# A change to a kernel

A Trainium2 kernel in raw Bass. Each change is traced through the code before it is run; then its result is given, and at the end why.

## The inputs

From the reference program:

~~~python
kernel_name = 'mk_macaron_d1_jaxref_r8_7b8864'
_drawn_inputs = setup_inputs
def setup_inputs(seed: int=0):
    np.random.seed(seed)
    _w = jnp.asarray
    def _L0_attn_setup():
        import jax, jax.numpy as jnp
        import numpy as np
        B, S, E, H, G = (2, 256, 256, 16, 4)
        D = E // H
        key = jax.random.key(seed)
        ks = jax.random.split(key, 7)
        scale = 1.0 / np.sqrt(E)
        x = jax.random.normal(ks[0], (B, S, E), dtype=jnp.float32)
        Wq = jax.random.normal(ks[1], (H, E, D), dtype=jnp.float32) * scale
        bq = jax.random.normal(ks[2], (H, D), dtype=jnp.float32) * 0.02
        Wk = jax.random.normal(ks[3], (G, E, D), dtype=jnp.float32) * scale
        bk = jax.random.normal(ks[4], (G, D), dtype=jnp.float32) * 0.02
        Wv = jax.random.normal(ks[5], (G, E, D), dtype=jnp.float32) * scale
        bv = jax.random.normal(ks[6], (G, D), dtype=jnp.float32) * 0.02
        return {'x': x, 'Wq': Wq, 'bq': bq, 'Wk': Wk, 'bk': bk, 'Wv': Wv, 'bv': bv}
    _L0_attn_in = _L0_attn_setup()
    def _L0_ffn_setup():
        import jax, jax.numpy as jnp
        import numpy as np
        H, I, E = (256, 512, 8)
        B, S = (2, 256)
        key = jax.random.key(seed)
        ks = jax.random.split(key, 5)
        scale = 0.02
        return {'hidden_states': jax.random.normal(ks[0], (B, S, H), dtype=jnp.float32), 'router_w': jax.random.normal(ks[1], (H, E), dtype=jnp.float32) * scale, 'gate_w': jax.random.normal(ks[2], (E, H, I), dtype=jnp.float32) * scale, 'up_w': jax.random.normal(ks[3], (E, H, I), dtype=jnp.float32) * scale, 'down_w': jax.random.normal(ks[4], (E, I, H), dtype=jnp.float32) * scale}
    _L0_ffn_in = _L0_ffn_setup()
    _d = {'L0_attn_x': _L0_attn_in['x'], 'L0_attn_Wq': _L0_attn_in['Wq'], 'L0_attn_bq': _L0_attn_in['bq'], 'L0_attn_Wk': _L0_attn_in['Wk'], 'L0_attn_bk': _L0_attn_in['bk'], 'L0_attn_Wv': _L0_attn_in['Wv'], 'L0_attn_bv': _L0_attn_in['bv'], 'L0_ffn_router_w': _L0_ffn_in['router_w'], 'L0_ffn_gate_w': _L0_ffn_in['gate_w'], 'L0_ffn_up_w': _L0_ffn_in['up_w'], 'L0_ffn_down_w': _L0_ffn_in['down_w']}
    _x0 = _d['L0_attn_x']
    _d['L0_attn_x'] = jax.random.normal(jax.random.fold_in(jax.random.key(seed), 1), (8, 256, 256), dtype=_x0.dtype)
    del _x0
    return _d
def setup_inputs(seed=0):
    import zlib
    import numpy as np
    out = dict(_drawn_inputs(seed))
    spreads = {}
    factors = {'L0_attn_bq': 8.0,
     'L0_attn_bk': 8.0,
     'L0_ffn_router_w': 4.376,
     'L0_ffn_gate_w': 4.08,
     'L0_ffn_up_w': 4.045,
     'L0_ffn_down_w': 4.043}
    for name, (base, spread) in spreads.items():
        noise = np.random.default_rng([zlib.crc32(name.encode()), seed]).standard_normal(out[name].shape)
        drawn = base * np.exp(spread * noise) if base else spread * noise
        out[name] = jnp.asarray(drawn.astype(out[name].dtype))
    for name, factor in factors.items():
        out[name] = (out[name] * factor).astype(out[name].dtype)
    return out
~~~

## The kernel

This version passes the check below. Parts that the changes do not touch are left out, as marked.

~~~python
from contextlib import ExitStack
import concourse.bass as bass
import numpy as np
from concourse import mybir
F32 = mybir.dt.float32
BF16 = mybir.dt.bfloat16
I32 = mybir.dt.int32
ALU = mybir.AluOpType
ACT = mybir.ActivationFunctionType
AX = mybir.AxisListType
P = 128
B, S, H = 8, 256, 256
T = B * S
NT = T // P
C = H // P
TB = S // P
NE, I = 8, 512
# ... lines 18 to 27 left out
WE = 3 * C * I
NH, NG, D = 16, 4, 16
HG = NH // NG
# ... lines 31 to 38 left out
WARM = 10
WARM_ARM = 8
WARM_REST = 6
DOUBLE = 5
FIRST_HALF = 2 * NG
AHEAD = NG + 3
SCORES = 3 * NG + 3
# ... lines 46 to 52 stand in the diff
FIRST_B = (6, 6)
FIRST = 5
STAGE = 8
SLOTS = 4
LOGIT_BANK = (3, 0, 0)
LOGIT_ROUNDS = ((0, 4), (4, 5), (5, 8))
SIDE = (0, 2)
SLOT_STEP = (5, 6)
FINAL = B - 1
# ... lines 62 to 70 stand in the diff
CONSTB = {"identb": P, "before": P, "ones": P, "iota": P, "toks": NT * 2, "mask": 2 * P}
CONSTB_AT = dict(zip(CONSTB, np.cumsum([0] + list(CONSTB.values())[:-1]).tolist()))
CONSTB_N = sum(CONSTB.values())
def split_partitions(a, n):
    (row, p), *cols = a.ap
    return bass.AP(a.tensor, a.offset, [[row * (p // n), n], [row, p // n], [1, int(np.prod([c for _, c in cols]))]])
def chunk(n):
# ... lines 78 to 120 left out
def macaron(nc, x, wq, bq, wkv, bk, bv, router, wall, constf, constb, onerow,
            out):
    with ExitStack() as ctx:
# ... lines 124 to 129 left out
        rows = dram("rows", (T, H))
        x2d = dram("x2d", (T, H))
        ffn_out = [x2d, out]
        W = sb("W", [P, NE * WE])
        xnrT = sb("xnrT", [P, C, S])
        wr = sb("wr", [P, C, NE])
        wrc = sb("wrc", [P, C, NE])
        wq_s = sb("wq_s", [P, C, NH * D])
        wkv_s = sb("wkv_s", [P, C, 2 * NG * D])
        bq_s = sb("bq_s", [P, 2])
# ... lines 140 to 178 left out
        JV = sb("JV", [P, 2 * 3 * S], BF16)
# ... lines 180 to 185 left out
        half = QB * NH * S // 2
        full = QB * (NH + NG) * S // 2
        shapes = (("xt", (NT, H)), ("q32", (NQB, 2, QW)), ("qr", (NQB, 2, QW)), ("qp", (2, 3, S)), ("xn", (2, TB, H)),
                  ("xnT", (2, C, S)), ("PT", (2, 3 * 512)))
# ... lines 190 to 202 left out
        avg = area[:, 0:P]
        zeros = PTf[:, 4 * I:5 * I]
        def part(at, *shape):
            n = int(np.prod(shape))
            names = "abc"[:len(shape)]
            v = area[:, at:at + n]
            if len(shape) > 1:
# ... lines 210 to 221 stand in the diff
        kp = JV[0:NG * D, 0:2 * 3 * S].rearrange("p (r k s) -> p r k s", r=2, k=3)
        Qs = area[:, 0:half].bitcast(BF16).rearrange("p (r h i n) -> p r h i n", r=QB, h=NH // 2, i=NQB)
        Ks = area[:, half:full].bitcast(BF16).rearrange("p (r h s) -> p r h s", r=QB, h=NG)
        V = sb("V", [P, VB, TB, NG, 2 * D])
        mxa = sb("mxa", [P, 2, NH // 2, NQB])
        nmx = sb("nmx", [P, NH // 2, NQB], BF16)
        mT = sb("mT", [NH // 2 * NQB, P], BF16)
# ... lines 229 to 231 left out
        OT = sb("OT", [P, 4, S])
        wide = xnrT[:].rearrange("p c s -> p (c s)")[:, 0:C * SLOTS * 32].rearrange("p (c q n) -> p c q n", c=C, q=SLOTS)
# ... lines 234 to 237 left out
        bank = [ctx.enter_context(nc.psum_tensor(f"bank{i}", [P, 512], F32)) for i in range(8)]
# ... lines 239 to 260 left out
        s_rs = [sem(f"s_rs{k}") for k in range(3)]
# ... lines 262 to 266 left out
        s_ls = sem("s_ls")
# ... lines 268 to 275 left out
        s_ia = [sem(f"s_ia{l}") for l in range(2)]
# ... lines 277 to 282 left out
        f_g = [[sem(f"f_g{l}_{i}") for i in range(XG)] for l in range(2)]
# ... lines 284 to 286 left out
        f_xs = [sem(f"f_xs{l}") for l in range(2)]
# ... lines 288 to 307 left out
        a_qs = [sem(f"a_qs{i}") for i in range(QB)]
# ... lines 309 to 313 left out
        a_mq = [sem(f"a_mq{i}") for i in range(QB)]
# ... lines 315 to 318 left out
        a_os = sem("a_os")
        a_ot = sem("a_ot")
# ... lines 321 to 337 left out
        def ln_stats(k, i, seen):
            t0, t1 = tiles(k, i)
            nc.vector.wait_ge(dve, seen[0])
            for t in range(t0, t1):
                nc.vector.bn_aggr(mv[:, t, :], bn[:, t, :]).then_inc(dve, 1)
            seen[0] += t1 - t0
            nc.vector.wait_ge(dve, seen[0])
            link(nc.vector.tensor_scalar(ve[:, t0:t1], mv[:, t0:t1, 1], EPS, None, ALU.add), seen)
            nc.vector.tensor_scalar(rs[:, t0:t1], ve[:, t0:t1].bitcast(I32), -0.5, RSQRT_MAGIC,
# ... lines 347 to 358 left out
        def newton(v, r, n, done, seen, steps=range(3)):
# ... lines 360 to 368 left out
        def newton_dve(v, r, n, done, seen, beside=()):
# ... lines 370 to 387 left out
        def ln_newton(k, i, seen, eng=nc.gpsimd):
            t0, t1 = tiles(k, i)
            v, r, n = ve[:, t0:t1], rsf[:, t0:t1], nw[:, t0:t1]
            eng.wait_ge(s_st[k], i + 1)
            if eng is nc.gpsimd:
                newton(v, r, n, s_rs[k], seen)
                return
            newton_dve(v, r, n, s_rs[k], seen)
        def of_round(a, b):
# ... lines 397 to 403 stand in the diff
        def round_tiles(b):
            if b == FINAL:
                return range(TB * (B - 2), NT)
            return ([TB * (b - 1) + i for i in range(TB)] if b >= 1 else []) + \
                   ([TB * (b + 5) + i for i in range(TB)] if b + 5 < B else [])
        def round_stats_next(b, seen):
            nc.vector.wait_ge(s_x[b + 5], 32)
            for t in range(TB * (b + 5), TB * (b + 6)):
                mark(nc.vector.bn_stats(bn[:, t, :], xt[:, t, :]), seen)
        def round_stats_done(b, seen):
            nc.vector.wait_ge(a_x3, PAIRS * B if b == FINAL else PAIRS * b)
            for t in range(TB * (b - 1), NT if b == FINAL else TB * b):
# ... lines 416 to 421 left out
        def aggregated(b):
            return sum(len(round_tiles(i)) for i in (*range(B - 1), FINAL) if i <= b)
# ... lines 424 to 433 left out
        def round_last(seen):
            round_stats(FINAL, seen)
            round_guess(FINAL, nc.vector, dve, seen)
            newton_dve(of_round(ve[:], FINAL), of_round(rsf, FINAL), of_round(nw[:], FINAL), s_rs[2], seen)
        def round_newton(b, seen, steps=range(3)):
            if 0 in steps:
                round_guess(b, nc.gpsimd, pool, seen)
            newton(of_round(ve[:], b), of_round(rsf, b), of_round(nw[:], b), s_rs[2], seen, steps)
# ... lines 442 to 444 left out
        def ln_apply(b, eng=nc.vector, which=range(TB)):
            done, n = (s_rs[1], 1 + (b >= 1) + (b >= 2)) if b < 5 else (s_rs[2], b - 4)
# ... lines 447 to 454 left out
        def ln_transpose(k, b, ps):
            if k == 0:
                nc.tensor.wait_ge(s_x[b], 16)
            elif k == 1:
                nc.tensor.wait_ge(s_xn, TB * (b + 1))
            else:
                nc.tensor.wait_ge(a_x3, PAIRS * (b + 1))
            src = xn[:, b % 2] if k == 1 else xt[:, TB * b:TB * b + TB]
            o = ps[:].rearrange("p (c s) -> p c s", c=C)
            for i in range(TB):
                for c in range(C):
                    last = nc.tensor.transpose(o[:, c, i * P:(i + 1) * P],
                                               src[:, i, c * P:(c + 1) * P], ident)
            last.then_inc(s_xp[k], 1)
        def ln_evacuate(k, b, ps):
            nc.scalar.wait_ge(s_xp[k], b + 1)
            dst = xnT[:, b % 2] if k < 2 else xnrT[:]
            nc.scalar.copy(dst, ps[:].rearrange("p (c s) -> p c s", c=C)).then_inc(s_xs[k], 1)
        def centre_pe():
# ... lines 474 to 476 left out
            for c in range(C):
                last = pe.matmul(bank[5][:, 0:NE], avg, wr[:, c, :], start=(c == 0), stop=(c == C - 1))
            last.then_inc(s_wc, 1)
        def centre_dve():
            v = nc.vector
            v.wait_ge(s_wc, 1)
            v.tensor_tensor(wrc[:], wr[:], bank[5][:, 0:NE].unsqueeze(1).to_broadcast([P, C, NE]),
# ... lines 484 to 493 left out
        def logits_first(b):
# ... lines 495 to 504 left out
            for c in range(C):
# ... lines 506 to 511 left out
        def logits_turn(i):
# ... lines 513 to 516 left out
            a.copy(turned[:, i % 2, 0:P], bank[LOGIT_BANK[i]][:, 0:P]).then_inc(s_lc, 1)
# ... lines 518 to 524 left out
        def logits(b, ps):
            pe = nc.tensor
            pe.wait_ge(s_xs[2], b + 1)
            for i in range(TB):
                for c in range(C):
                    last = pe.matmul(ps[:, i * NE:(i + 1) * NE], xnrT[:, c, i * P:(i + 1) * P],
                                     wrc[:, c, :], start=(c == 0), stop=(c == C - 1))
            last.then_inc(s_lp[1], 1)
        def logits_tiles(b, ps):
            pe = nc.tensor
            pe.wait_ge(s_xs[2], b + 1)
            for c in range(C):
# ... lines 537 to 541 left out
        def logits_tiles_copy(b, ps):
            a = nc.scalar
            a.wait_ge(s_lt, B + b + 1)
            a.copy(xnrT[:, 0, 0:P], ps[:, 0:P]).then_inc(s_lc, 1)
        def logits_tiles_pick(b, ps):
            pe = nc.tensor
            pe.wait_ge(s_lc, len(LOGIT_ROUNDS) + b + 1)
            pe.matmul(ps[:, S:S + TB * NE], xnrT[:, 0, 0:P], cst("pick")[:, 0:TB * NE],
                      start=True, stop=True).then_inc(s_lp[1], 1)
        def logits_copy(b, ps):
            a = nc.scalar
            a.wait_ge(s_lp[1], b + 1)
            a.copy(lg[:, TB * b:TB * b + TB], ps[:, 0:TB * NE].rearrange("p (t e) -> p t e", e=NE)).then_inc(s_ls, 1)
        def route_scale(l, phase):
            v = nc.vector
            t0, t1 = PHASE_TILES[phase]
            if l == 0:
                v.wait_ge(s_lp[0], 2 + phase)
                v.wait_ge(s_rs[0], phase + 1)
# ... lines 561 to 567 stand in the diff
        def route_exp(l, phase):
            a = nc.scalar
            t0, t1 = PHASE_TILES[phase]
            a.wait_ge(s_sg[l], phase + 1)
            a.activation(sg[:, t0:t1], sg[:, t0:t1], ACT.Exp, scale=-1.0).then_inc(s_ex[l], 1)
        def rows_written(eng, phase):
            if phase == 0:
                eng.wait_ge(s_rowa, 16 * BA)
            else:
                eng.wait_ge(s_rowb, 16 * (B - BA))
        def write_rows(eng, b):
            eng.wait_ge(a_x3, PAIRS * (b + 1))
            eng.dma_start(rows[S * b:S * b + S, :].rearrange("(t p) f -> p t f", p=P),
                          xt[:, TB * b:TB * b + TB, :]).then_inc(s_rowa if b < BA else s_rowb, 16)
        def route_choice(l, phase, seen, parts=(0, 1, 2)):
            v = nc.vector
            t0, t1 = PHASE_TILES[phase]
            n = t1 - t0
            sgt, eqt, pmt, payt, prt, valst = (a[:, t0:t1] for a in (sg, eq, pm, pay, pr, vals))
            mxt = payt[:, :, 0]
            desc = cst("desc").unsqueeze(1).to_broadcast([P, n, NE])
            if 0 in parts:
                mark(v.tensor_copy(payt[:, :, 1], mv[:, t0:t1, 0]), seen)
                mark(v.tensor_copy(payt[:, :, 2], rsf[:, t0:t1]), seen)
                v.wait_ge(s_ex[l], phase + 1)
# ... lines 593 to 595 left out
            if 1 in parts:
# ... lines 597 to 599 left out
                v.tensor_tensor(oh[:, t0:t1], desc, pmt.unsqueeze(2).to_broadcast([P, n, NE]),
                                ALU.is_equal).then_inc(s_oh[l], 1)
            if 2 in parts:
                mark(v.tensor_copy(valst[:, :, 0:2], cstb("toks").rearrange("p (t k) -> p t k", k=2)[:, t0:t1]), seen)
# ... lines 604 to 625 left out
        def slots(l, phase, seen, ps):
            v = nc.vector
            j0, n = ((0, NE), (NE, NSB))[phase]
            done = (s_ia, s_ib)[phase][l]
            v.wait_ge((s_sa, s_sb)[phase][l], 1)
            link(v.tensor_copy(sl[:, :, 0:n], ps[:, 0:NV * n].rearrange("p (k j) -> p k j", k=NV)), seen)
            link(v.scalar_tensor_tensor(out=tf[:, 0:n], in0=sl[:, 0, 0:n], scalar=float(PAD), in1=sl[:, 1, 0:n],
                                        op0=ALU.add, op1=ALU.add), seen)
            v.tensor_scalar(gidx[:, j0:j0 + n], tf[:, 0:n], float((TA * P, T)[phase] - 1), None,
                            ALU.min).then_inc(done, 1)
            v.tensor_copy(sidx[:, j0:j0 + n], tf[:, 0:n]).then_inc(done, 1)
            msj = ms[:, :, j0:j0 + n]
            link(v.tensor_tensor(msj, sl[:, 2:5, 0:n], sl[:, 5:8, 0:n], ALU.add), seen)
            link(v.tensor_tensor(msj, msj, sl[:, 8:11, 0:n], ALU.add), seen)
            if phase == 0:
                mark(v.tensor_copy(na[:, 0, :], ps[:, NV * NE:NV * NE + NE]), seen)
            link(v.tensor_scalar(msj[:, 0], msj[:, 0], 0.5, None, ALU.mult), seen)
# ... lines 643 to 728 left out
        def warm(n=WARM, ps=bank[3]):
            for i in range(n):
                nc.tensor.matmul(ps[:], identb, cb[:, 0:4 * P], start=True, stop=True)
# ... lines 732 to 783 left out
        def gather(l, j):
            table = (x, rows)[l]
            if l == 1 and j < NE:
                table = rows[0:TA * P]
            gather_from(table, xg[:, j % XG, :], tile_of(j), f_g[l][j % XG])
# ... lines 789 to 796 left out
        def scattered(l, n):
# ... lines 798 to 800 left out
            if n < 2 * NE + NO:
                p.wait_ge(f_g[l][n % XG], 16 * (n // XG + 1))
        def further_pool(l, j, used):
# ... lines 804 to 809 left out
            with p.If(used > j - NP):
                if j + 1 < 2 * NE + NO:
                    gather(l, j + 1)
                further_pool(l, j + 1, used)
# ... lines 814 to 826 left out
        def first_further_pool(j, used):
# ... lines 828 to 831 left out
            with p.If(used > j - NP):
                p.wait_ge(f_o[0], j - 1)
                scatter(0, j - 2)
                if j + 1 < 2 * NE + NO:
                    gather(0, j + 1)
                first_further_pool(j + 1, used)
            with p.Else():
                closing_pool(j)
        def zero_rows(p):
            p.memset(zeros, 0.0).then_inc(s_const, 1)
            p.wait_ge(s_const, 4)
            p.wait_ge(s_x[B - 1], 16)
            p.dma_start(x2d[0:S, :].rearrange("(t p) f -> p t f", p=P),
# ... lines 845 to 854 stand in the diff
            for j in range(1, NP - 1 if l == 0 else NP):
                if j == FIRST_B[l]:
                    p.wait_ge(s_ib[l], 2)
                    if l == 1:
                        rows_written(p, 1)
                    gather(l, ahead)
                    ahead += 1
# ... lines 862 to 865 left out
                if FIRST + j - 1 < NE:
                    gather(l, FIRST + j - 1)
                if FIRST_B[l] <= j:
                    for n in range(ahead, min(ahead + 1 + (j > FIRST_B[l]), j + XG, NP + 1)):
                        gather(l, n)
# ... lines 871 to 873 left out
                    p.wait_ge(s_sb[l], 1)
                    load_group(j - STAGE)
            used = tiles_over(p, l)
            if l == 0:
                first_further_pool(NP, used)
            else:
                further_pool(l, NP, used)
# ... lines 881 to 893 stand in the diff
            pe = nc.tensor
            k = mixed_before(n)
            pe.wait_ge(f_h[l], n + 1)
            if k >= 1:
                pe.wait_ge(f_hs[l], k)
            for i in range(IC):
                last = pe.transpose(bank[4][:, i * P:(i + 1) * P], hh[:, n % 2, i * P:(i + 1) * P], ident)
            last.then_inc(f_hp[l], 1)
        def ffn_gate_up(l, j, off):
            pe = nc.tensor
            pe.wait_ge(f_xs[l], j + 1)
# ... lines 905 to 907 left out
            for m, done in ((0, f_gp), (1, f_up)):
                ps = bank[2 * m + j % 2]
                for c in range(C):
                    w = (m * C + c) * I
                    if j == MIX:
                        for q in range(NQ):
                            last = pe.matmul(ps[SUB * q:SUB * q + SUB, :], xT[:, j % 2, c, SUB * q:SUB * q + SUB],
                                             stage[:, q, w:w + I], start=(c == 0), stop=(c == C - 1),
                                             tile_position=(0, SUB * q))
# ... lines 917 to 922 stand in the diff
                            w = off + (m * C + c) * I + i * P
                            last = pe.matmul(ps[:, i * P:(i + 1) * P], W[:, w:w + P], xT[:, j % 2, c, :],
                                             start=(c == 0), stop=(c == C - 1))
                last.then_inc(done[l], 1)
        def down_sum(n):
            return bank[7 if n >= DOUBLE and n % 2 else 6][:, 0:H]
        def ffn_down(l, n, off):
# ... lines 930 to 937 left out
            for i in range(IC):
                at = 2 * C * I + i * H
                if n == MIX:
                    for q in range(NQ):
                        last = pe.matmul(y[SUB * q:SUB * q + SUB, :], hT[:, n % 2, i, SUB * q:SUB * q + SUB],
                                         stage[:, q, at:at + H], start=(i == 0), stop=(i == IC - 1),
                                         tile_position=(0, SUB * q))
                else:
                    last = pe.matmul(y, hT[:, n % 2, i, :],
                                     W[:, bass.ds(off + at, H)] if mixed(n) else W[:, off + at:off + at + H],
                                     start=(i == 0), stop=(i == IC - 1))
            last.then_inc(f_y[l], 1)
        def further_pe(l, j, used, off):
# ... lines 951 to 954 left out
            with pe.If(used <= j - NP):
# ... lines 956 to 958 left out
            with pe.Else():
# ... lines 960 to 965 left out
                further_pe(l, j + 1, used, at_j)
# ... lines 967 to 974 left out
                rest_pe(j - 1, False)
        def ffn_pe(l):
            pe = nc.tensor
            offs = [(tile_of(j) % NE) * WE for j in range(NP)]
            for j in range(NP):
                if j == 0:
                    ffn_transpose(l, 0)
# ... lines 982 to 988 stand in the diff
                if j == MIX:
                    pe.wait_ge(s_sw, 16 * NQ * (l + 1))
                if j == MIX + 1:
                    ffn_transpose_hidden(l, MIX)
                ffn_gate_up(l, j, offs[j])
                if j + 1 < NP:
                    ffn_transpose(l, j + 1)
# ... lines 996 to 1002 left out
                    ffn_down(l, j - 1, offs[j - 1])
                if j == MIX - 2:
                    used = tiles_over(pe, l)
            further_pe(l, NP, used, offs[NP - 1])
        def ffn_act(l):
            a = nc.scalar
            def copy_tile(n):
# ... lines 1010 to 1016 stand in the diff
                a.copy(hT[:, n % 2], bank[4][:].rearrange("p (i s) -> p i s", i=IC)).then_inc(f_hs[l], 1)
            def gate(n):
                a.wait_ge(f_gp[l], n + 1)
                if n >= 2:
                    a.wait_ge(f_h[l], n - 1)
                a.activation(sil[:, n % 2, :], bank[n % 2][:], ACT.Silu).then_inc(f_si[l], 1)
            def further(n, used):
# ... lines 1024 to 1026 left out
                with a.If(used > n - NP):
# ... lines 1028 to 1031 left out
                    further(n + 1, used)
                if mixed(n - 1):
                    with a.Else():
                        copy_hidden(n - 1)
            for j in range(NP):
                if j == 0:
                    copy_tile(0)
# ... lines 1039 to 1048 stand in the diff
                    logits_copy(B - 1, bank[7])
                if l == 1 and j == 1:
                    route_exp(1, 1)
            further(NP, tiles_over(a, l))
        def normalise(l, n):
            v = nc.vector
            v.wait_ge(f_g[l][n % XG], 16 * (n // XG + 1))
            if n >= 2:
                v.wait_ge(f_xp[l], n - 1)
            t = tile_of(n)
            v.tensor_scalar(xs[:, n % 2, :], xg[:, n % XG, :], ms[:, 1, t:t + 1], ms[:, 2, t:t + 1],
                            ALU.subtract, ALU.mult).then_inc(f_xl[l], 1)
        def ffn_dve(l, seen):
            v = nc.vector
            def finish(n):
# ... lines 1064 to 1067 left out
                v.scalar_tensor_tensor(out=ob[:, n % OB, :], in0=down_sum(n),
                                       scalar=ms[:, 0, t:t + 1], in1=xg[:, n % XG, :],
                                       op0=ALU.mult, op1=ALU.add).then_inc(f_o[l], 1)
            def hidden(n):
# ... lines 1072 to 1081 left out
                v.tensor_tensor(out, sil[:, n % 2, :], bank[2 + n % 2][:], ALU.mult).then_inc(f_h[l], 1)
            def further(n, used):
# ... lines 1084 to 1088 left out
                with v.If(used > n - NP):
                    hidden(n - 1)
                    finish(n - 2)
                    normalise(l, n)
                    if l == 0:
                        owners(n)
                    further(n + 1, used)
                with v.Else():
                    hidden(n - 1)
                    finish(n - 2)
                    finish(n - 1)
# ... lines 1100 to 1106 stand in the diff
                    route_scale(1, 1)
                if ahead < j < NP - 1:
                    normalise(l, j + 1)
                if l == 0 and j >= NP - 2:
                    owners(j)
                if j == NP - 1:
                    further(NP, tiles_over(v, l))
                    return
                hidden(j)
                if j < ahead:
                    normalise(l, j + 2)
# ... lines 1118 to 1131 left out
                if j == SLOT_STEP[l]:
                    slots(l, 1, seen, bank[4])
# ... lines 1134 to 1139 left out
        def a_proj_q(b, ps=(bank[7], bank[7]), halves=(0, 1)):
# ... lines 1141 to 1143 left out
            for m in halves:
                for c in range(C):
                    last = pe.matmul(ps[m][:, m * S:(m + 1) * S], wq_s[:, c, m * P:(m + 1) * P],
                                     xnT[:, b % 2, c, :], start=(c == 0), stop=(c == C - 1))
                last.then_inc(a_q, 1)
        def a_proj_kv(b, ps=bank[6]):
            for c in range(C):
                last = nc.tensor.matmul(ps[:, 0:S], wkv_s[:, c, :], xnT[:, b % 2, c, :],
                                        start=(c == 0), stop=(c == C - 1))
            last.then_inc(a_kv, 1)
        def a_vt_act(b, ps=bank[6]):
# ... lines 1155 to 1158 left out
            a.copy(vT[NG * D:P], ps[NG * D:P, 0:S]).then_inc(a_vt, 1)
        def a_vt_pe(b, ps=bank[6]):
            nc.tensor.wait_ge(a_vt, b + 1)
            nc.tensor.wait_ge(a_k32, b + 1)
            for i in range(TB):
                last = nc.tensor.transpose(ps[:, S + i * NG * D:S + (i + 1) * NG * D],
                                           vT[NG * D:P, i * P:(i + 1) * P], ident[NG * D:P, NG * D:P])
            last.then_inc(a_vp, 1)
        def a_split_act(b, ps=(bank[7], bank[7])):
# ... lines 1168 to 1170 left out
            for m in range(2):
                a.wait_ge(a_q, 2 * b + (m + 1 if ps[0] is not ps[1] else 2))
                last = a.activation(q32[:, :, m, :], ps[m][:, m * S:(m + 1) * S].rearrange("p (i q) -> p i q", i=NQB),
                                    ACT.Identity, bias=bq_s[:, m:m + 1])
# ... lines 1175 to 1178 left out
        def a_high_q(b):
            a = nc.scalar
            if b >= 2:
                a.wait_ge(a_qs[(b - 2) % QB], stacks_written(b - 2))
            a.wait_ge(a_q32, b + 1)
            a.copy(qp[:, b % 2, 0], q32[:]).then_inc(a_qh, 1)
        def a_high_k(b):
            a = nc.scalar
            a.wait_ge(a_k32, b + 1)
            a.copy(kp[:, b % 2, 0], k32[:]).then_inc(a_qh, 1)
        def a_split_act3(b):
            a = nc.scalar
            a.wait_ge(a_qr, 2 * b + 1)
            a.copy(qp[:, b % 2, 1], qr[:]).then_inc(a_qm, 1)
            a.wait_ge(a_qr, 2 * b + 2)
            a.copy(kp[:, b % 2, 1], kr[:]).then_inc(a_qm, 1)
# ... lines 1195 to 1197 left out
        def a_split_k(b, ps=bank[6]):
# ... lines 1199 to 1202 left out
            v.tensor_scalar(k32[:], ps[0:NG * D, 0:S], bk_s[:], None, ALU.add).then_inc(a_k32, 1)
        def a_keys_act(b, ps):
# ... lines 1205 to 1207 left out
            a.activation(k32[:], ps[0:NG * D, 0:S], ACT.Identity, bias=bk_s[:]).then_inc(a_k32, 1)
        def a_split_v(b, ps=bank[6]):
            v = nc.vector
            v.wait_ge(a_vp, b + 1)
            v.tensor_tensor(V[:, b % VB, :, :, 0:D],
                            ps[:, S:S + TB * NG * D].rearrange("p (t g d) -> p t g d", t=TB, g=NG),
# ... lines 1214 to 1231 left out
        def a_stack_q(eng, b, part):
            r = b % QB
            if b >= QB and part == 0:
                eng.wait_ge(a_st, 3 * NG * (b - QB + 1))
            eng.wait_ge((a_qh, a_qm, a_ql)[part], 2 * b + 1)
            third = qp[:, b % 2, part].rearrange("p i m q -> p (i m q)")
            for k in [k for k, q in enumerate(Q_PART) if q == part]:
                eng.dma_start(Qs[k * D:k * D + D, r].rearrange("d h i n -> d (h i n)"), third).then_inc(a_qs[r], 16)
        def a_first_q(eng, part, half):
            i0 = NQB // 2 * (1 - half)
            eng.wait_ge((a_qh, a_qm, a_ql)[part], 1)
            third = qp[:, 0, part, i0:i0 + NQB // 2].rearrange("p i m q -> p (i m q)")
            for k in [k for k, q in enumerate(Q_PART) if q == part]:
                eng.dma_start(Qs[k * D:k * D + D, 0, :, i0:i0 + NQB // 2].rearrange("d h i n -> d h (i n)"),
                              third).then_inc((a_qa, a_qs[0])[half], 16)
        def a_stack_k(eng, b, part, done=None):
            r = b % QB
            eng.wait_ge((a_qh, a_qm, a_ql)[part], 2 * b + 2)
            third = kp[:, b % 2, part]
            for k in [k for k, q in enumerate(K_PART) if q == part]:
                eng.dma_start(Ks[k * D:k * D + D, r].rearrange("d g s -> d (g s)"), third).then_inc(
                    done or (a_qs[r] if b else a_qa), 16)
        def a_stack(sp, b):
            for part in range(3):
                a_stack_q(sp, b, part)
                a_stack_k(sp, b, part)
        def stacks_written(b):
            n = 16 * (len(Q_PART) + len(K_PART))
            return n * (b // QB) + (16 * len(Q_PART) if b % QB == 0 else n)
        def a_max_row(sp, b):
            r = b % QB
            sp.wait_ge(a_ms, b + 1)
            sp.dma_start(Qs[KROWS:KROWS + 1, r].rearrange("o h i n -> o (h i n)"), mT[:]).then_inc(a_mq[r], 16)
        def a_max_pe(n):
# ... lines 1266 to 1268 left out
            r = b % QB
# ... lines 1270 to 1303 left out
        def a_neg_pe(b):
            pe = nc.tensor
            pe.wait_ge(a_nm, b + 1)
            pe.transpose(bankm[0:NH // 2 * NQB, 0:P], nmx[:].rearrange("p h i -> p (h i)"), identb).then_inc(a_mp, 1)
        def a_neg_copy(b):
            v = nc.vector
            v.wait_ge(a_mp, b + 1)
            if b >= 1:
                v.wait_ge(a_mq[(b - 1) % QB], 16 * ((b - 1) // QB + 1))
            v.tensor_copy(mT[:], bankm[0:NH // 2 * NQB, 0:P]).then_inc(a_ms, 1)
        def a_scores(n, u):
            pe = nc.tensor
            b, g = divmod(n, NG)
            r = b % QB
            if g == 0 and u == 0:
                pe.wait_ge(a_mq[r], 16 * (b // QB + 1))
# ... lines 1320 to 1322 left out
            for h in range(2):
                o = bank[u][:, h * S:(h + 1) * S].rearrange("p (m i q) -> p i m q", m=2, i=2)
# ... lines 1325 to 1342 left out
        def a_values(n):
# ... lines 1344 to 1349 left out
            c0 = (n % 2) * S
            early = PT[:, n % 2, 0:1024].rearrange("p (u h q) -> p h u q", u=2, h=HG)
            for h in range(HG):
                pe.matmul(bank[5][32 * h:32 * h + 32, c0:c0 + S].rearrange("p (u q) -> p u q", u=2),
                          V[:, b % VB, 0, g, :], early[:, h], start=True, stop=False, tile_position=(0, 32 * h))
            for h in range(HG):
                last = pe.matmul(bank[5][32 * h:32 * h + 32, c0 + P:c0 + S], V[:, b % VB, 1, g, :],
# ... lines 1357 to 1359 left out
        def a_values_copy(n):
# ... lines 1361 to 1364 left out
            a.copy(OT[:, n % 4, :], bank[5][:, (n % 2) * S:(n % 2) * S + S]).then_inc(a_os, 1)
        def heads_bank(k):
            return bank[3] if k >= LATE_PAIR and k % 2 else bank[7]
        def a_heads_pe(k):
            pe = nc.tensor
            pe.wait_ge(a_os, 2 * k + 2)
            if k > LATE_PAIR:
                pe.wait_ge(a_x3, k - 1)
            elif k == LATE_PAIR:
                pe.wait_ge(a_am, 3 * NG * B)
                pe.wait_ge(a_x3, k - 1)
            elif k >= 1:
                pe.wait_ge(a_x3, k)
            for i in range(TB):
                for m in range(2):
                    at_ = (2 * i + m) * P
                    last = pe.transpose(heads_bank(k)[:, at_:at_ + P], OT[:, (2 * k + m) % 4, i * P:(i + 1) * P], ident)
            last.then_inc(a_ot, 1)
# ... lines 1383 to 1391 left out
        def a_heads_add(k, seen):
            b, m = divmod(k, PAIRS)
# ... lines 1394 to 1397 left out
        def owners(n):
# ... lines 1399 to 1402 left out
            v.tensor_scalar(own[:, n % 2, P:S], cstb("iota"), float(P), tok, ALU.add, ALU.is_equal).then_inc(s_own, 1)
        def rest_pe(n, first):
# ... lines 1405 to 1407 left out
            for i in range(TB):
                last = pe.matmul(bank[0][:, i * H:(i + 1) * H], own[:, n % 2, i * P:(i + 1) * P], ob[:, n % OB, :],
# ... lines 1410 to 1418 left out
        def attention_pe():
            pe = nc.tensor
            warm(WARM_ARM)
            pe.wait_ge(s_st[1], 1)
            warm(WARM_REST)
            pe.wait_ge(s_aw, 16 * 5)
            ln_transpose(1, 0, PRO_T[0])
            a_proj_q(0, PRO_Q[0])
            a_proj_kv(0, PRO_KV[0])
            warm(WARM_REST)
            pe.wait_ge(a_qr, 2)
            warm(WARM_REST)
            ln_transpose(1, 1, PRO_T[1])
            a_vt_pe(0, PRO_KV[0])
            warm(2)
            a_proj_q(1, PRO_Q[1])
            a_proj_kv(1, PRO_KV[1])
            ln_transpose(1, 2, PRO_T[2])
            warm(2, bank[0])
            pe.wait_ge(s_one, 16)
            for n in range(3 * AHEAD):
# ... lines 1440 to 1451 left out
                if 3 * NG - 2 <= n < SCORES:
                    warm(2, bank[0])
                if n == 3 * NG - 1:
                    a_neg_pe(0)
                if n == 3 * NG + 1:
                    a_vt_pe(2, PRO_KV[2])
                    pe.wait_ge(a_q32, 3)
                    ln_transpose(1, 3, PRO_T[3])
                if n == SCORES:
                    warm(3, bank[0])
# ... lines 1462 to 1464 left out
            for n in range(NG * B):
# ... lines 1466 to 1470 left out
                if n >= 2 and n % 2 == 0:
                    pe.wait_ge(a_q32, min(b + (3, 4)[g > 0], B))
                    a_heads_pe(n // 2 - 1)
# ... lines 1474 to 1477 left out
                if g == 2 and b >= 1:
                    pe.wait_ge(a_ms, min(b + 2, B))
                    if b >= 2:
                        pe.wait_ge(s_ls, b - 1)
                    ln_transpose(2, b - 1, bank[6])
# ... lines 1483 to 1488 left out
                if g == 1:
                    if b >= 2:
                        pe.wait_ge(s_ls, b - 1)
# ... lines 1492 to 1504 left out
                if g == 0 and b == B - 3:
                    pe.wait_ge(s_ls, b - 1)
                    warm(5, bank[6])
                if n == LATE + 2:
                    warm(WARM_RANKS, bank[4])
                    first_ranks_pe(1, bank[4], bank[4][:, P:])
                if n == LATE + 4:
                    first_slots_pe(1, bank[4][:, P:])
                if g == 3 and b + 4 < B:
                    pe.wait_ge(a_ms, b + 2)
# ... lines 1515 to 1523 stand in the diff
        PRO_KV = (bank[5], bank[2], bank[5])
        @block.sync
        def _(sp):
            for b in range(B):
                sp.dma_start(xt[:, TB * b:TB * b + TB, :],
                             x[S * b:S * b + S, :].rearrange("(t p) f -> p t f", p=P)).then_inc(s_x[b], 16)
            def load_expert(e):
# ... lines 1531 to 1539 left out
            for dst, src in ((wq_s[:], wq.rearrange("(c p) e -> p c e", p=P)),
                             (wkv_s[:], wkv.rearrange("(c p) e -> p c e", p=P)),
                             (bq_s[:], bq), (bk_s[:], bk), (bv_s[:], bv)):
# ... lines 1543 to 1545 left out
            for b in range(B):
                if b == 1:
                    sp.wait_ge(s_fin[0], 1)
                sp.dma_start(xt[:, TB * b:TB * b + TB, :],
                             x2d[S * b:S * b + S, :].rearrange("(t p) f -> p t f", p=P)).then_inc(s_x[b], 16)
# ... lines 1551 to 1576 left out
        def _(p):
# ... lines 1578 to 1593 left out
            for n in range(NG * B):
# ... lines 1595 to 1597 left out
                if g < TB and b + 4 < B:
                    ln_apply(b + 4, p, (g,))
                if g == 2 and b + 3 < B:
                    a_split_dve3(b + 3, p)
                if g == 3 and b < B - 3:
                    round_newton(b, seen)
                if n == LATE - 2:
# ... lines 1605 to 1612 stand in the diff
            a.dma_start(cf[:], constf).then_inc(s_cf, 16)
            a.dma_start(wr[:], router.rearrange("(c p) e -> p c e", p=P)).then_inc(s_wr, 16)
            a.dma_start(cb[:], constb).then_inc(s_cb, 16)
            for b in range(B):
                if b >= 2:
                    a.wait_ge(s_lt, b - 1)
                ln_evacuate(0, b, bank[6 + b % 2])
# ... lines 1620 to 1626 left out
            ln_evacuate(1, 0, PRO_T[0])
# ... lines 1628 to 1633 left out
            ln_evacuate(1, 1, PRO_T[1])
            a_split_act(1, PRO_Q[1])
            a_vt_act(1, PRO_KV[1])
            ln_evacuate(1, 2, PRO_T[2])
# ... lines 1638 to 1643 left out
            a_high_q(2)
            a_high_k(2)
            a_vt_act(2, PRO_KV[2])
            a_split_act3(2)
            ln_evacuate(1, 3, PRO_T[3])
            for u in range(3):
                a_exp(0, u)
# ... lines 1651 to 1656 stand in the diff
                if prep and g == 1:
                    a_split_act2(b + 3)
                if prep and g == 2:
                    a_split_act3(b + 3)
                if more:
                    a_exp(n + 1, 1)
                if g == 3 and b >= 1:
                    logits_tiles_copy(b - 1, bank[6])
                if more:
                    a_exp(n + 1, 2)
                if g == 2 and b >= 1:
                    ln_evacuate(2, b - 1, bank[6])
                    write_rows(a, b - 1)
                a_values_copy(n)
                if prep and g == 0:
                    a_split_act(b + 3)
                    a_vt_act(b + 3)
                if g == 3 and b >= 1:
                    logits_copy(b - 1, bank[6][:, S:])
                if n == LATE:
# ... lines 1677 to 1683 stand in the diff
            seen = [0]
            v.memset(R1[:, 0:4, :], 0.0).then_inc(s_zero, 1)
            v.memset(avg, 1.0 / H).then_inc(s_zero, 1)
            for t in range(*tiles(0, 0)):
                ln_sums(0, t, seen)
                if t == 1:
                    centre_dve()
# ... lines 1691 to 1693 left out
            t0, t1 = tiles(0, 1)
# ... lines 1695 to 1700 left out
            slots(0, 0, seen, bank[1])
            for t in range(t0 + 2, t1):
                ln_sums(0, t, seen)
            ln_stats(0, 1, seen)
            normalise(0, 0)
            ln_newton(0, 1, seen, v)
            normalise(0, 1)
# ... lines 1708 to 1719 left out
            t0, t1 = tiles(1, 2)
            for t in range(t0, t1 - TB):
# ... lines 1722 to 1727 left out
            for t in range(t1 - TB, t1):
# ... lines 1729 to 1740 left out
                    a_split_v(1, PRO_KV[1])
                    ln_apply(3)
                if n == 3 * NG:
                    a_split_v(2, PRO_KV[2])
            for n in range(NG * B):
                b, g = divmod(n, NG)
                prep = b + 3 < B
# ... lines 1748 to 1759 stand in the diff
                if pair:
# ... lines 1761 to 1767 stand in the diff
                if g == 1 and b + 1 < B:
                    a_neg_copy(b + 1)
                for c in chunks(n, 2):
                    a_max_dve(c)
                if g == 0 and b + 1 < B:
                    a_neg_dve(b + 1)
                if g == 0 and b + 5 < B:
                    round_stats_next(b, seen)
                if n == LATE:
                    route_scale(1, 0)
                    round_stats(B - 2, seen)
                if n == LATE + 1:
                    route_choice(1, 0, seen, (0, 1))
                if n == LATE + 2:
                    route_choice(1, 0, seen, (2,))
# ... lines 1783 to 1790 stand in the diff
            ffn_dve(1, seen)
        @block.tensor
        def _(pe):
            pe.wait_ge(s_zero, 1)
            for i in range(WARM_FRONT):
                pe.matmul(bank[3][:], R1[:, 0, :], R1[:, 0:4, :].rearrange("p t r -> p (t r)"), start=True, stop=True)
            pe.wait_ge(s_cf, 16)
            for b in range(B):
                if b >= 2:
                    pe.wait_ge(s_xs[0], b - 1)
                ln_transpose(0, b, bank[6 + b % 2])
# ... lines 1802 to 1816 left out
            warm(WARM_WAIT // 2, bank[2])
            logits_pick(2)
            warm(WARM_WAIT // 2, bank[2])
            ffn_pe(0)
def kernel(**inputs):
# ... lines 1822 to 1826 left out
    wq = a["L0_attn_Wq"].reshape(NH // 2, 2, H, D).transpose(2, 1, 3, 0).reshape(H, -1)
    bq = a["L0_attn_bq"].reshape(NH // 2, 2, D).transpose(1, 2, 0).reshape(2, P)
    arrays = {
        "x": a["L0_attn_x"].reshape(T, H),
        "wq": np.ascontiguousarray(wq),
        "bq": np.ascontiguousarray(bq.T),
        "wkv": np.concatenate([a["L0_attn_Wk"].transpose(1, 2, 0).reshape(H, -1),
                               a["L0_attn_Wv"].transpose(1, 0, 2).reshape(H, -1)], 1),
# ... lines 1835 to 1840 left out
        "onerow": np.ones((1, QB * NG * S), ml_dtypes.bfloat16),
# ... lines 1842 to 1845 left out
    out = nc.dram_tensor("out", (T, H), F32, kind="ExternalOutput").ap()
    macaron(nc, *args, out)
    r = run_bass_kernel_spmd(nc, [arrays], core_ids=[0])
    return r.results[0]["out"].reshape(B, S, H)
~~~

## The check

Each version is built for the chip and then run in the instruction-level simulator with its race detector on. The run must end, and the outputs must be finite and agree with the reference within bounds. A version can fail by a data race, a semaphore race, a deadlock, NaN or inf, wrong values, a read of memory that it has not written, or a refusal by the build. The simulator fills memory that was never written with NaN and refuses most reads of bytes that still belong to an earlier tile.

## Change 1, to the kernel above

~~~diff
--- before.py
+++ after.py
@@ -46,7 +46,6 @@
 WARM_FRONT = 7
 WARM_WAIT = 12
 WARM_RANKS = 3
-WARM_LAST = 9
 PHASE_TILES = ((0, TA), (TA, NT))
 NV = 11
 XG, OB, QB, VB = NE, 4, 3, 4
@@ -62,9 +61,10 @@
 NQV = 4
 QW = 64
 NQB = S // QW
-LATE = NH // 4 * B - 7
+LATE = NH // 4 * B - 8
 PAIRS = NG // 2
-LATE_PAIR = (LATE + 1) // 2
+LATE_PAIR = PAIRS * B - 3
+EARLY_ROWS = 2
 CONST = {"ident": P, "desc": NE, "lower": NE * NE, "srow": NSB, "base": NE, "end": NE, "over": NE, "prow": 1, "pick": 2 * P // 4}
 CONST_AT = dict(zip(CONST, np.cumsum([0] + list(CONST.values())[:-1]).tolist()))
 CONST_N = sum(CONST.values())
@@ -210,12 +210,12 @@
                 v = v.rearrange(f"p ({' '.join(names)}) -> p {' '.join(names)}",
                                 **dict(zip(names, shape)))
             return v, at + n
-        xT, used = part(0, 2, C, P)
+        xg, used = part(0, XG, H)
+        xT, used = part(used, 2, C, P)
         xs, used = part(used, 2, H)
         sil, used = part(used, 2, I)
         hT, used = part(used, 2, IC, P)
         ob, used = part(used, OB, H)
-        xg, used = part((QB - 1) * NH * S // 2, XG, H)
         kv32 = sb("kv32", [P, S])
         k32, vT = kv32[0:NG * D], kv32
         kr = sb("kr", [NG * D, S])
@@ -397,7 +397,7 @@
             a = a.rearrange("p (b t) -> p b t", t=TB)
             lo, hi = max(b - 1, 0), b + 5
             if b == FINAL:
-                return a[:, B - 2:B]
+                return a[:, B - 3:B]
             if b == 0:
                 return a[:, hi:hi + 1]
             return a[:, lo:hi + 1:hi - lo] if hi < B else a[:, lo:lo + 1]
@@ -561,7 +561,7 @@
                 raw = bank[(4, 3)[phase]][:, t0 * NE:t1 * NE].rearrange("p (t e) -> p t e", e=NE)
             else:
                 v.wait_ge(s_ls, t1 // TB)
-                v.wait_ge(s_rs[2], (t1 // TB + 1, FINAL + 1)[phase])
+                v.wait_ge(s_rs[2], (t1 // TB + 1, FINAL)[phase])
                 raw = lg[:, t0:t1]
             v.tensor_tensor(sg[:, t0:t1], raw, rsf[:, t0:t1].unsqueeze(2).to_broadcast([P, t1 - t0, NE]),
                             ALU.mult).then_inc(s_sg[l], 1)
@@ -845,10 +845,9 @@
                         zeros.rearrange("p (t f) -> p t f", t=TB)).then_inc(s_plain, 16)
         def ffn_pool(l, seen):
             p = nc.gpsimd
-            p.wait_ge(s_ia[l], 1)
-            if l == 1:
-                rows_written(p, 0)
-            for j in range(FIRST):
+            if l == 0:
+                p.wait_ge(s_ia[l], 1)
+            for j in range(EARLY_ROWS if l == 1 else 0, FIRST):
                 gather(l, j)
             p.wait_ge(s_ia[l], 2)
             ahead = NE
@@ -881,13 +880,15 @@
             p.memset(fin[:], 0.0).then_inc(s_fin[l], 1)
         def weights_at(k):
             return nc.tensor.value_load(eoff[0:1, bass.ds(k, 1)], min_val=0, max_val=(NE - 1) * WE)
+        def tile_bank(l, n):
+            return bank[1 if l == 1 and n == 0 else 5]
         def ffn_transpose(l, n):
             pe = nc.tensor
             pe.wait_ge(f_xl[l], n + 1)
             if n >= 1:
                 pe.wait_ge(f_xs[l], n)
             for c in range(C):
-                last = pe.transpose(bank[5][:, c * P:(c + 1) * P],
+                last = pe.transpose(tile_bank(l, n)[:, c * P:(c + 1) * P],
                                     xs[:, n % 2, c * P:(c + 1) * P], ident)
             last.then_inc(f_xp[l], 1)
         def ffn_transpose_hidden(l, n):
@@ -917,6 +918,8 @@
                     elif mixed(j):
                         last = pe.matmul(ps[:], xT[:, j % 2, c, :], W[:, bass.ds(off + w, I)],
                                          start=(c == 0), stop=(c == C - 1))
+                if l == 1 and j == 0 and m == 1:
+                    ln_transpose(2, B - 1, bank[4])
                 if not mixed(j):
                     for i in range(IC):
                         for c in range(C):
@@ -982,7 +985,8 @@
                     if l == 0:
                         warm(2, bank[2])
                     else:
-                        ln_transpose(2, B - 1, bank[4])
+                        a_heads_pe(PAIRS * B - 1)
+                        pe.wait_ge(s_ls, B - 1)
                 if l == 0 and j < NE:
                     pe.wait_ge(s_w[j], 48)
                     pe.nop().then_inc(s_pace, 1)
@@ -1010,7 +1014,7 @@
                 a.wait_ge(f_xp[l], n + 1)
                 if n >= 2:
                     a.wait_ge(f_up[l], n - 1)
-                a.copy(xT[:, n % 2], bank[5][:, 0:H].rearrange("p (c s) -> p c s", c=C)).then_inc(f_xs[l], 1)
+                a.copy(xT[:, n % 2], tile_bank(l, n)[:, 0:H].rearrange("p (c s) -> p c s", c=C)).then_inc(f_xs[l], 1)
             def copy_hidden(n):
                 a.wait_ge(f_hp[l], mixed_before(n) + 1)
                 a.wait_ge(f_y[l], n - 1)
@@ -1039,10 +1043,12 @@
                     if l == 0:
                         route_exp(0, 1)
                     else:
-                        ln_evacuate(2, B - 1, bank[4])
+                        write_rows(a, B - 1)
                 if j == MIX + 1:
                     copy_hidden(MIX)
                 gate(j)
+                if l == 1 and j == 0:
+                    ln_evacuate(2, B - 1, bank[4])
                 if j + 1 < NP:
                     copy_tile(j + 1)
                 if l == 1 and j == 0:
@@ -1100,7 +1106,6 @@
             ahead = SLOT_STEP[l]
             for j in range(NP):
                 if l == 1 and j == 0:
-                    normalise(l, 0)
                     normalise(l, 1)
                     round_last(seen)
                 if l == 1 and j == 1:
@@ -1515,9 +1520,6 @@
                     if b >= 1:
                         pe.wait_ge(s_ls, b)
                     ln_transpose(1, b + 4, bank[6])
-            a_heads_pe(PAIRS * B - 1)
-            pe.wait_ge(s_ls, B - 1)
-            warm(WARM_LAST, bank[2])
             ffn_pe(1)
         PRO_T = (bank[6], bank[0], bank[6], bank[7])
         PRO_Q = ((bank[7], bank[4]), (bank[1], bank[1]), (bank[7], bank[7]))
@@ -1605,8 +1607,11 @@
                     round_newton(B - 3, seen, (0, 1))
                 if n == LATE - 1:
                     round_newton(B - 3, seen, (2,))
-                if LATE + 2 <= n < LATE + 5:
-                    round_newton(B - 2, seen, (n - LATE - 2,))
+                if n == LATE + 5:
+                    p.wait_ge(s_ia[1], 1)
+                    rows_written(p, 0)
+                    for j in range(EARLY_ROWS):
+                        gather(1, j)
             ffn_pool(1, seen)
         @block.scalar
         def _(a):
@@ -1651,6 +1656,8 @@
             for n in range(NG * B):
                 b, g = divmod(n, NG)
                 more = n + 1 < NG * B
+                if not more:
+                    a.activation(sil[0:1, 0, 0:1], bq_s[0:1, 0:1], ACT.Silu)
                 prep = b + 3 < B
                 if more:
                     a_exp(n + 1, 0)
@@ -1677,7 +1684,6 @@
                     route_exp(1, 0)
                 if g == 3 and b + 4 < B:
                     ln_evacuate(1, b + 4, bank[6])
-            write_rows(a, B - 1)
             ffn_act(1)
         @block.vector
         def _(v):
@@ -1748,12 +1754,14 @@
                 if g == 1 and prep:
                     a_split_k(b + 3)
                 pair = n >= 2 and n % 2 == 0
+                if n == LATE + 5:
+                    slots(1, 0, seen, bank[4][:, P:])
                 for c in chunks(n, 0):
                     a_max_dve(c)
                 if pair:
                     a_heads_sum(n // 2 - 1, seen)
                     a_heads_div(n // 2 - 1, seen)
-                if g == 2 and 1 <= b < B - 2:
+                if g == (1 if b == B - 3 else 2) and 1 <= b < B - 2:
                     round_stats_done(b, seen)
                 if g == 1 and prep:
                     a_split_v(b + 3)
@@ -1761,7 +1769,7 @@
                     a_heads_add(n // 2 - 1, seen)
                 for c in chunks(n, 1):
                     a_max_dve(c)
-                if g == 2 and b < B - 2:
+                if g == (1 if b == B - 3 else 2) and b < B - 2:
                     round_aggr(b, seen)
                 if g == 1 and prep:
                     a_split_dve2(b + 3)
@@ -1783,8 +1791,7 @@
                     first_values(1, seen)
                 if n == LATE + 3:
                     first_ranks(1, seen, bank[4])
-                if n == LATE + 5:
-                    slots(1, 0, seen, bank[4][:, P:])
+            normalise(1, 0)
             a_heads_sum(PAIRS * B - 1, seen)
             a_heads_div(PAIRS * B - 1, seen)
             a_heads_add(PAIRS * B - 1, seen)
~~~

### Trace

1. The diff, hunk by hunk:
 - `WARM_LAST` goes. `LATE` goes from 25 to 24, `LATE_PAIR` is written as 16-3=13, and `EARLY_ROWS=2` is new.
 - In `area`, `xg` moves to word 0 and xT, xs, sil, hT, ob follow.
 - `of_round(FINAL)` covers three batches. The phase-1 route waits `s_rs[2]` at FINAL=7.
 - `ffn_pool(1)` starts its gathers at 2. `tile_bank` puts layer 1's tile 0 in bank 1.
 - `ln_transpose(2, 7, bank[4])` moves into `ffn_gate_up`. `a_heads_pe(15)` and the `s_ls` wait move after `ffn_transpose(1,0)`.
 - ACT: `write_rows(7)` and `ln_evacuate(2,7)` move, and a one-element Silu is added.
 - DVE: `normalise(1,0)` goes before `a_heads_sum(15)`, round 5 moves to n=21, and `slots(1,0)` goes to the head of n=29.
 - Pool: `round_newton(6)` is dropped, and two gathers are added at n=29.

2. Layout of `area`. `half`=3*16*256/2=6144 words, so each Q slot r is 2048 words. New: xg 0–2048 (slot 0), xT 2048–2560, xs 2560–3072, sil 3072–4096 (slot 1), hT 4096–5120, ob 5120–6144 (slot 2). The end equals `half`, so Ks is untouched, and the total is the same as before. Slot 0 holds batches 0, 3, 6, and slot 1 holds 1, 4, 7.

3. Could the early gathers overwrite batch 6's queries? They write words 0–512 at Pool n=29 after `p.wait_ge(s_ia[1], 1)`. DVE raises that in `slots`, which waits `s_sa[1]` from PE's `first_slots_pe` at n=28. Batch 6 is n=24..27, and its values already had to be computed from its scores; PE matmuls complete in program order by the Trainium skill's tensor-engine page. Closed.

4. Could `normalise(1,0)` overwrite batch 7's queries? xs[0] is words 2560–2816. Each of the eight h entries takes 4*128 bf16 = 256 words, so this is slot 1, h=2. Group g holds heads 4g..4g+3, that is h=2g and 2g+1, so h=2 belongs to group 1, n=29. DVE waited for `a_heads_pe(14)` of PE n=30, past the scores of n=29. Group 3, possibly still running, reads 3584–4096 only. No overlap.

5. The added Silu writes `sil[0:1, 0, 0:1]`, word 3072, h=4, group 2 (n=30). ACT has by then run `a_exp(30,*)` and `a_exp(31,*)`, which consume those scores. Its input `bq_s` was loaded and used long before. `gate(0)` later rewrites the word after waiting for `f_gp`, which PE raises only behind its wait for `f_xs` of ACT's `copy_tile(0)`, issued after this Silu, and it signals `f_si` before DVE reads. Legal and ordered.

6. Layer 0 with xg at 0. `avg = area[:, 0:P]` now lies under xg[0]. `gather(0,0)` waits `s_ia[0]` from `slots(0,0)`, after `centre_dve` waited `s_wc` from the matmuls reading avg. Closed. On leaving layer 0, batches 1 and 2 load behind `s_wait`-style `s_fin[0]`, covering slots 1 and 2.

7. Correction of a name in step 6: the wait is `sp.wait_ge(s_fin[0], 1)` before b=1. Batch 0 is loaded before that wait, and its queries now land on xg. Used xg tiles are read by DVE `finish` before its own later LN work for batch 0. A gather prefetched but unused is awaited by Pool before `s_fin`. If `a_first_q` is issued from SP or Pool it stands after that point in program order. The issuing lines are left out, so this stays a small open risk.

8. Routing at `LATE`=24. `route_scale(1,0)` needs `s_ls` for the phase-0 batches; LATE=25 passed with the same count, since `logits_copy` runs at n=23 and next at 27. Newton of round 5 runs at Pool n=22, 23. Its stats move to DVE n=21: `a_x3`>=10 means pairs 0..9, and pair 9 is added at n=20. `round_stats(6)` at n=24 needs `a_x3`>=12; pair 11 is added earlier in that iteration. No cycle.

9. Counting `s_rs[2]`: rounds 0..5 give 6 and the final gives 7, which the new wait asks for. Batch 5's variance comes from `round_stats(6)`, and its root from the final over `a[:, 5:8]`. The shapes of ve, rsf and nw agree. Phase 0 does not need batch 5.

10. Bank 4 at PE n=26: `warm(WARM_RANKS, bank[4])` has no wait of its own. At n=26, g=2, an earlier line waits `a_ms >= min(8, 8)`, raised by `a_neg_copy(7)` at DVE n=25 after all maxima. So the last max reads are past.

11. Bank 1 for tile 0: the scores' bank 1 was last read by `a_exp(31,1)`, and PE's `a_values(31)` consumed that result before `ffn_pe`. ACT copies bank 1 out, `f_xs`=1, and `ffn_gate_up(0)` waits for it, so j=1's gate write of bank 1 is ordered. Tile 1's transpose into bank 5 waits `f_xs`>=1, which follows `a_values_copy(31)` on ACT.

12. Bank 3: heads pair 15 is there. Formerly `f_xl`=1 came after `a_heads_add(15)`; now it does not. The j=1 up matmul writes bank 3. Before it PE runs `ln_transpose(2, 7, bank[4])`, waiting `a_x3`>=16, which is that add. Closed. Bank 4 there follows `slots(1,0)` on DVE because `f_xl`>=1 came first.

13. Deadlock at the turn. PE: transpose 0, heads 15 (`a_os` 32, `a_x3` 14), gate 0, LN transpose, up 0, transpose 1. DVE: normalise 0, heads 15, normalise 1, final round. ACT: copy_tile 0, `write_rows(7)` waiting `a_x3` 16, gate 0, evacuate, copy_tile 1. Each wait names an earlier item of its own or another queue. `f_xl` counts tiles 0, 1, 2 in order.

14. `rows` table: the early gathers read `rows[0:TA*P]` after `rows_written(p, 0)`, and the later writes touch other rows.

15. Weighing: every new overlap printed has an ordering line. The riskiest access is `normalise(1,0)` into xs inside batch 7's live query slot, closed by the group-1 bytes and DVE's wait for `a_heads_pe(14)`. The open point is step 7. Forecast: it runs clean.

Verdict before the run: it passes the check (chance of passing: 73 in 100).

### Result

The version passed the check. It also gave the right result on a Trainium2 chip.

## Why change 1 passed

A near version failed with a data race:

~~~text
PsumBankConflict: PSUM bank conflict (core 0): Activation READ(bank5) and the earlier PE WRITE(bank5) both use PSUM bank 5, partitions 0-31, and nothing orders them: the earlier instruction is PE instruction #1652 and engine Activation is only synchronized with PE instructions through #1649.
Prior Instruction I-7182 :  PE Matmult out=[dt.float32@bank5_set+128:[[512, 128], [1, 128]]] in=[dt.float32@cf_set:[[311, 128], [1, 128]], dt.float32@area_set+2688:[[19456, 128], [1, 128]]] start_tensor_calc=True stop_tensor_calc=True is_transpose=True tile_size=(128, 128) tile_position=(0, 0)  update:S[f_xp1]++1
[cut]
~~~

From that version to this one (the hunks that bear on the fault; 5 others are left out):

~~~diff
--- before.py
+++ after.py
@@ -881,4 +881,6 @@
         def weights_at(k):
             return nc.tensor.value_load(eoff[0:1, bass.ds(k, 1)], min_val=0, max_val=(NE - 1) * WE)
+        def tile_bank(l, n):
+            return bank[1 if l == 1 and n == 0 else 5]
         def ffn_transpose(l, n):
             pe = nc.tensor
@@ -887,5 +889,5 @@
                 pe.wait_ge(f_xs[l], n)
             for c in range(C):
-                last = pe.transpose(bank[5][:, c * P:(c + 1) * P],
+                last = pe.transpose(tile_bank(l, n)[:, c * P:(c + 1) * P],
                                     xs[:, n % 2, c * P:(c + 1) * P], ident)
             last.then_inc(f_xp[l], 1)
@@ -1013,5 +1015,5 @@
                 if n >= 2:
                     a.wait_ge(f_up[l], n - 1)
-                a.copy(xT[:, n % 2], bank[5][:, 0:H].rearrange("p (c s) -> p c s", c=C)).then_inc(f_xs[l], 1)
+                a.copy(xT[:, n % 2], tile_bank(l, n)[:, 0:H].rearrange("p (c s) -> p c s", c=C)).then_inc(f_xs[l], 1)
             def copy_hidden(n):
                 a.wait_ge(f_hp[l], mixed_before(n) + 1)
~~~

The place most easily broken is tile 0's transpose in layer 1. Change 1 moves `a_heads_pe(PAIRS * B - 1)`, whose `pe.wait_ge(a_os, 2 * k + 2)` is 32, from before `ffn_pe(1)` to after `ffn_transpose(1, 0)`. That transpose waits for `f_xl[1]` >= 1, which `normalise(1, 0)` now raises before the last heads. So nothing makes PE wait for ACT's copy of group 31 out of bank 5.

The near version still wrote `bank[5]`. Its message names PE's transpose, with input `area_set+2688` (`xs[0]` at 2560, second chunk of 128) and `f_xp1`, against an Activation read of bank 5. That read is likely `a_values_copy(31)`; the message does not print it. The two use different columns, 256–511 and 128–255, but the message and the Trainium skill's PSUM page guard bank and partitions, not addresses.

Here `tile_bank` returns `bank[1 if l == 1 and n == 0 else 5]`, used by both the transpose and `copy_tile`. Bank 1's last scores are read by `a_exp(31, 1)`, ahead of `a_values(31)` on PE (its waits are left out). Tile 1 returns to bank 5 behind `pe.wait_ge(f_xs[l], n)`, which ACT raises after `a_values_copy(31)`.

The trace in hindsight. The forecast was right. Step 11 decided it: it follows bank 1 to its last reader and returns tile 1 to bank 5 behind `f_xs`. It does not say that tile 0 in bank 5 would collide with ACT's last copy, and step 15 ranks the `xs` overlap as riskier. Steps 3, 4 and 11 rest partly on left-out lines of `a_scores` and `a_values`; step 7 leaves the issuer of `a_first_q` open. The simulator found no race there, and the chip run gave the right result.

To carry over. When a change moves a PE block with its waits behind another PSUM write, list what those waits protected and check the moved-up write by bank and partitions, not by columns.
